# A change to a kernel

A Trainium2 kernel in raw Bass. Each change is traced through the code before it is run; then its result is given, and at the end why.

## The inputs

From the reference program:

~~~python
kernel_name = 'mk_seq_preln_d1_jaxref_r8_7c46b5'
~~~

The reference program's inputs, by name, type and shape:

~~~text
L0_attn_x: float32 [1, 2048, 128]
L0_attn_Wq: float32 [128, 128]
L0_attn_Wkv: float32 [256, 128]
L0_attn_Wo: float32 [128, 128]
L0_ffn_w_gate: float32 [352, 128]
L0_ffn_w_up: float32 [352, 128]
L0_ffn_w_down: float32 [128, 352]
~~~

## The kernel

This version passes the check below.

~~~python
from contextlib import ExitStack
import concourse.bass as bass
from concourse import mybir
F32 = mybir.dt.float32
BF16 = mybir.dt.bfloat16
I32 = mybir.dt.int32
U32 = mybir.dt.uint32
ALU = mybir.AluOpType
ACT = mybir.ActivationFunctionType
AX_X = mybir.AxisListType.X
P = 128
N, D = 2048, 128
HEADS, DH = 16, 8
INNER = 352
CHUNK = 512
TILES = CHUNK // P
CHUNKS = N // CHUNK
QUAD = 4
QUADS = HEADS // QUAD
BLOCK = 16
XB = D // BLOCK
HB = INNER // BLOCK
LN_EPS = 1e-5
DEN_EPS = 1e-8
MASKED = -3.0e38
Q_PARTS = (0, 0, 1, 1, 0, 2)
K_PARTS = (0, 1, 0, 1, 2, 0)
MAX_ROW = DH * len(Q_PARTS)
SCORE_RING = 3
PROB_RING = 3
PROB_BANK = SCORE_RING
ACC_BANK = 6
SHARED_BANK = 7
P_RING = 14
GROUP = 2
GROUPS = TILES // GROUP
GW = GROUP * P
HALF = INNER // 2
MAX_WAIT = 8
OUT_WAIT = 3
SHARED_GAP = 2
URGENT = 4
SETUP_BY = 0.55
FFN_RATE = (1.0, 0.52, 0.52, 0.52)
Q_BUFS = 3
PV_LAG = 2
MARGIN = 4096
EXPONENT = 0x7F800000
ROUND_BASE = 1.5 * 2.0 ** 22
TIE_DOWN = 1.0 - 2.0 ** -22
W_ROWS = 88
W_TILES = 2 * INNER // W_ROWS
W_JOBS = W_TILES // 2
Q_STEPS = 10
POOL_STEPS = (7, 8)
DOWN_TILES = ((0, 128), (128, 128), (256, 96))
def make_plan():
    units = [(c, g) for c in range(CHUNKS) for g in range(QUADS)]
    scores, score_end, cost = [], [], 0
    for u, (c, g) in enumerate(units):
        for t in range(TILES):
            for h in range(QUAD):
                for kg in range(c + 1):
                    w = CHUNK if kg < c else (t + 1) * P
                    cost += w
                    scores.append((("score", u, c, g, t, h, kg, w), cost))
        score_end.append(cost)
    probs, prob_start, pcost = [], [], 0
    for u, (c, g) in enumerate(units):
        prob_start.append(pcost)
        last = TILES * (c + 1)
        for kt in range(last):
            off = max(0, kt - TILES * c) * P
            pcost += QUAD * (CHUNK - off)
            probs.append((u, c, g, kt, off, kt == last - 1, pcost))
    prob_start.append(pcost)
    def score_target(p):
        for u in range(len(units)):
            if p < prob_start[u + 1]:
                a = score_end[u] + MARGIN
                b = (score_end[u + 1] if u + 1 < len(units) else score_end[u]) + MARGIN
                return a + (b - a) * (p - prob_start[u]) / (prob_start[u + 1] - prob_start[u])
        return cost + MARGIN
    setup = {c: [("ln_stats", c), ("ln_rstd", c)] + [("clear", c, g) for g in range(QUADS)] + [("ln_norm", c), ("x_T", c), ("proj_q", c), ("proj_k", c),
                 ("rest_1", c, 0), ("part_2", c, 0), ("part_3", c, 0), ("spread", c, 0),
                 ("rest_1", c, 1), ("part_2", c, 1), ("part_3", c, 1), ("spread", c, 1), ("proj_v", c)]
             for c in range(CHUNKS)}
    def quant(*jobs):
        return [("quant", job, i) for i in range(Q_STEPS) for job in jobs]
    weights = quant(("w", 0), ("w", 1)) + quant(("w", 2), ("w", 3)) + [("w_T", 0), ("w_T", 1)]
    weights += quant(("wd", 0), ("wd", 1)) + [("wd_T",)]
    def gate_up(c, t):
        return [("gate_up", c, t, 0), ("h_mul", c, t, 0), ("gate_up", c, t, 1), ("h_mul", c, t, 1)]
    def ffn(c):
        s = [(k, c, n) for k in ("attn_T", "out_proj", "f_stats", "f_rstd", "f_norm") for n in range(GROUPS)]
        s += quant(*[("x", c, n) for n in range(GROUPS)]) + [("f_T", c, n) for n in range(GROUPS)]
        for t in range(0, TILES, 2):
            s += gate_up(c, t) + gate_up(c, t + 1) + quant(("h", c, t), ("h", c, t + 1))
            s += [("h_T", c, t), ("down", c, t), ("h_T", c, t + 1), ("down", c, t + 1)]
        return s
    plan = []
    scores_at = [0, 0]
    later = []
    queues = {"setup": [], "ffn": []}
    credit = {"setup": 0.0, "ffn": 0.0}
    since_shared = [0]
    def place_scores(target):
        while scores_at[0] < len(scores) and scores_at[1] < target:
            step, total = scores[scores_at[0]]
            if step[3:7] == (0, 0, 0, 0) and step[2] > 0:
                place_all("setup")
            plan.append(step)
            scores_at[:] = scores_at[0] + 1, total
            if scores_at[0] == len(scores) or scores[scores_at[0]][0][1] != step[1]:
                plan.append(("max", *step[1:4]))
                later.append([MAX_WAIT, ("max_T", *step[1:4])])
    def place_all(name):
        plan.extend(queues[name])
        queues[name].clear()
    def between(rate):
        since_shared[0] += 1
        for e in later:
            e[0] -= 1
        ripe = [e for e in later if e[0] <= 0]
        for e in ripe:
            if e[1][0] not in SHARED_USERS or since_shared[0] >= SHARED_GAP or e[0] < -URGENT:
                later.remove(e)
                if e[1][0] == "ffn_starts":
                    queues["ffn"] += ffn(e[1][1])
                    continue
                plan.append(e[1])
                if e[1][0] in SHARED_USERS:
                    since_shared[0] = 0
                    return
        for name in ("setup", "ffn"):
            credit[name] = min(credit[name] + rate[name], 4)
            while queues[name] and credit[name] >= 1:
                if queues[name][0][0] in SHARED_USERS and since_shared[0] < SHARED_GAP:
                    break
                step = queues[name].pop(0)
                plan.append(step)
                credit[name] -= 1
                if step[0] in SHARED_USERS:
                    since_shared[0] = 0
                    break
    def place_pv():
        v = waiting.pop(0)
        plan.append(("pv", *v))
        if v[-1]:
            u, c, g = v[:3]
            plan.append(("acc", u, c, g))
            later.append([OUT_WAIT, ("out_T", u, c, g)])
            later.append([OUT_WAIT + 2, ("attn_norm", u, c, g)])
            if g == QUADS - 1 and c < CHUNKS - 1:
                later.append([OUT_WAIT + 4, ("ffn_starts", c)])
    plan += setup[0]
    waiting = []
    place_scores(score_target(0))
    for u, c, g, kt, off, is_last, end in probs:
        if kt == 0:
            if g == 0:
                if c == 0:
                    queues["ffn"] += weights
                rate = {"setup": 0, "ffn": FFN_RATE[c]}
                if c + 1 < CHUNKS:
                    queues["setup"] += setup[c + 1]
                    rate["setup"] = len(setup[c + 1]) / (SETUP_BY * QUADS * QUAD * TILES * (c + 1))
            for e in [e for e in later if e[1][0] == "max_T" and e[1][1] <= u]:
                later.remove(e)
                plan.append(e[1])
        start = score_target(end - QUAD * (CHUNK - off))
        for h in range(QUAD):
            plan.append(("prob", u, c, g, kt, off, h))
            place_scores(start + (score_target(end) - start) * (h + 1) / QUAD)
            if h == 1 and len(waiting) >= PV_LAG:
                place_pv()
            between(rate)
        waiting.append((u, c, g, kt, off, is_last))
    while waiting:
        place_pv()
    place_all("ffn")
    plan += [e[1] for e in later] + ffn(CHUNKS - 1)
    return plan
SHARED_USERS = {"x_T", "proj_q", "proj_k", "proj_v", "max_T", "out_T", "attn_T", "out_proj",
                "f_T", "gate_up", "h_T", "down", "w_T", "wd_T"}
DRAINED_BY = {"out_T": "attn_norm", "gate_up": "h_mul"}
def share_banks(steps):
    plan, use_of, drains, holder, moved = [], {}, [0] * 8, [None] * 8, set()
    early = None
    scores_left = sum(s[0] == "score" for s in steps)
    started, turn = False, 0
    for step in steps:
        if step in moved:
            continue
        if step[0] in SHARED_USERS:
            banks = (SHARED_BANK,) if started and scores_left else (SHARED_BANK, *range(SCORE_RING))
            turn += 1
            b = banks[turn % len(banks)]
            if holder[b]:
                moved.add(holder[b])
                plan.append(holder[b])
            holder[b] = (DRAINED_BY[step[0]], *step[1:]) if step[0] in DRAINED_BY else None
            use_of[step] = (len(use_of), b, drains[b])
            drains[b] += 1
        elif step[0] == "score":
            if not started:
                early = set(use_of), list(drains)
            started = True
            scores_left -= 1
        holder = [None if x == step else x for x in holder]
        plan.append(step)
    return plan, use_of, *early
def bass_preln_attention_fp4_ffn(nc, x, wq_t, wk_t, wv_t, wo_t, w_gate, w_up, w_down, out):
    plan, use_of, before_scores, early_drains = share_banks(make_plan())
    score_users = range(SCORE_RING)
    score_no = {s: i for i, s in enumerate(s for s in plan if s[0] == "score")}
    prob_no = {s[1:]: i for i, s in enumerate(s for s in plan if s[0] == "prob")}
    step_done, done_by = {}, {"vec": 0, "pool": 0}
    jobs = []
    for s in plan:
        if s[0] == "quant":
            job, i = s[1:]
            eng = "pool" if i in POOL_STEPS and job[0] in "xh" and job[1] < CHUNKS - 1 else "vec"
            done_by[eng] += 1
            step_done[job, i] = (eng, done_by[eng])
            if i == 0:
                jobs.append(job)
    pv_no = {s: i for i, s in enumerate(s for s in plan if s[0] == "pv")}
    last_score = {}
    for s, i in score_no.items():
        last_score[s[1]] = i + 1
    probs_until = {s[1]: i + 1 for s, i in prob_no.items()}
    last_pv = {s[1]: i + 1 for s, i in pv_no.items()}
    diag_no = {}
    for s in prob_no:
        _, c, _, kt, _, _ = s
        if kt >= TILES * c:
            diag_no[s] = len(diag_no) + 1
    max_T = {s[1]: s for s in plan if s[0] == "max_T"}
    out_T = {s[1]: s for s in plan if s[0] == "out_T"}
    pv_user = {}
    for s, n in pv_no.items():
        _, u, c, g, kt, off, _ = s
        for h in range(QUAD):
            pv_user[prob_no[(u, c, g, kt, off, h)]] = n
    with ExitStack() as ctx:
        def sb(name, shape, dt):
            return ctx.enter_context(nc.sbuf_tensor(name, shape, dt))
        def psum(name, shape, dt):
            return ctx.enter_context(nc.psum_tensor(name, shape, dt))
        def sem(name):
            return ctx.enter_context(nc.semaphore(name))
        QP = sb("QP", [P, 2, HEADS, CHUNK], BF16)
        KP = sb("KP", [P, HEADS, N], BF16)
        V1 = sb("V1", [P, N // P, HEADS, DH + 1], F32)
        probs = sb("probs", [P, P_RING, CHUNK], F32)
        x_sb = sb("x_sb", [P, 2, TILES, D], F32)
        wqk = sb("wqk", [P, 2, D], F32)
        wv = sb("wv", [P, D], F32)
        wo = sb("wo", [P, D], F32)
        wgu_in = sb("wgu_in", [W_ROWS, W_TILES, D], F32)
        wd_in = sb("wd_in", [P, INNER], F32)
        wgu_T = sb("wgu_T", [P, 2 * INNER], F32)
        wd_T = sb("wd_T", [P, len(DOWN_TILES), P], F32)
        ident = sb("ident", [P, P], F32)
        ident_b = sb("ident_b", [P, P], BF16)
        mask_b = sb("mask_b", [P, P], BF16)
        minus_half = sb("minus_half", [P, TILES], F32)
        stats = sb("stats", [P, TILES, 6], F32)
        mean_var = sb("mean_var", [P, TILES, 2], F32)
        var_eps = sb("var_eps", [P, TILES], F32)
        rstd = sb("rstd", [P, TILES], F32)
        xn = sb("xn", [P, TILES, D], F32)
        xn_T = sb("xn_T", [P, CHUNK], F32)
        qk_full = sb("qk_full", [P, 2, CHUNK], F32)
        qk_rest = sb("qk_rest", [P, 2, CHUNK], F32)
        parts = sb("parts", [P, 2, 3, CHUNK], BF16)
        part_max = sb("part_max", [P, 2, TILES, QUAD, CHUNKS], F32)
        neg_max = sb("neg_max", [P, 2, TILES, QUAD], F32)
        neg_rest = sb("neg_rest", [P, 2, TILES, QUAD], F32)
        neg_parts = sb("neg_parts", [P, 2, TILES, 3, QUAD], BF16)
        neg_row = sb("neg_row", [3 * QUAD, 2, CHUNK], BF16)
        acc_sb = sb("acc_sb", [P, CHUNK], F32)
        den = sb("den", [P, TILES, QUAD], F32)
        rden = sb("rden", [P, TILES, QUAD], F32)
        attn = sb("attn", [P, 2, TILES, D], F32)
        attn_T = sb("attn_T", [P, 2, GW], F32)
        x1 = sb("x1", [P, 2, GROUP, D], F32)
        f_stats = sb("f_stats", [P, 2, GROUP, 6], F32)
        f_mean_var = sb("f_mean_var", [P, 2, GROUP, 2], F32)
        f_var_eps = sb("f_var_eps", [P, 2, GROUP], F32)
        f_rstd = sb("f_rstd", [P, 2, GROUP], F32)
        fx = sb("fx", [P, 2, GW], F32)
        q_a = sb("q_a", [P, Q_BUFS, INNER], F32)
        q_m = sb("q_m", [P, Q_BUFS, INNER], F32)
        q_scale = sb("q_scale", [P, Q_BUFS, 3, HB], F32)
        fxq_T = sb("fxq_T", [P, 2, GW], F32)
        th = sb("th", [P, 2, INNER], F32)
        hg = sb("hg", [P, 2, INNER], F32)
        hq_T = sb("hq_T", [P, 2, len(DOWN_TILES), P], F32)
        y_sb = sb("y_sb", [P, 2, D], F32)
        ps = psum("ps", [P, 8, CHUNK], F32)
        x_loaded = [sem(f"x_loaded{b}") for b in range(2)]
        w_loaded = sem("w_loaded")
        wf_loaded = sem("wf_loaded")
        idents_ready = sem("idents_ready")
        ops_cleared = [sem(f"ops_cleared{op}") for op in range(2)]
        v_cleared = sem("v_cleared")
        pool_chain = sem("pool_chain")
        stats_done, means_done, rstd_done, xn_done = sem("stats_done"), sem("means_done"), sem("rstd_done"), sem("xn_done")
        shared_filled = sem("shared_filled")
        shared_drained = {b: sem(f"shared_drained{b}") for b in (*range(SCORE_RING), SHARED_BANK)}
        rest_done, part2_done, part3_done = sem("rest_done"), sem("part2_done"), sem("part3_done")
        qk_spread = sem("qk_spread")
        score_filled, score_reduced = sem("score_filled"), sem("score_reduced")
        neg_max_done, neg_parts_done, neg_spread = sem("neg_max_done"), sem("neg_parts_done"), sem("neg_spread")
        prob_filled, prob_done, diag_masked = sem("prob_filled"), sem("prob_done"), sem("diag_masked")
        acc_cleared = sem("acc_cleared")
        pv_done, acc_drained = sem("pv_done"), sem("acc_drained")
        den_done, rden_done = sem("den_done"), sem("rden_done")
        f_stats_done, f_means_done, f_rstd_done, f_norm_done = (
            sem("f_stats_done"), sem("f_means_done"), sem("f_rstd_done"), sem("f_norm_done"))
        quant_done = {"vec": sem("quant_done_vec"), "pool": sem("quant_done_pool")}
        tanh_done = sem("tanh_done")
        silu_done = sem("silu_done")
        y_stored = [sem(f"y_stored{b}") for b in range(2)]
        def filled(step):
            return use_of[step][0] + 1
        def wait_drained(eng, step):
            _, b, before = use_of[step]
            eng.wait_ge(shared_drained[b], before + 1)
        def wait_quant(eng, job, i=Q_STEPS - 1):
            by, n = step_done[job, i]
            eng.wait_ge(quant_done[by], n)
        def blocks(ap):
            return ap.rearrange("p (b k) -> p b k", k=BLOCK)
        def quant_views(job):
            if job[0] == "w":
                data, rows = wgu_in[:, 2 * job[1]:2 * job[1] + 2].rearrange("p r k -> p (r k)"), W_ROWS
            elif job[0] == "wd":
                data, rows = wd_in[:, job[1] * HALF:(job[1] + 1) * HALF], P
            elif job[0] == "x":
                data, rows = fx[:, job[2]], P
            else:
                data, rows = hg[:, job[2] % 2], P
            n, k = data.shape[-1], jobs.index(job) % Q_BUFS
            small = [q_scale[0:rows, k, j, 0:n // BLOCK] for j in range(3)]
            return data, q_a[0:rows, k, 0:n], q_m[0:rows, k, 0:n], small, rows, n // BLOCK
        x_view = x.rearrange("(c t p) d -> c p t d", t=TILES, p=P)
        out_view = out.rearrange("(c t p) d -> c t p d", t=TILES, p=P)
        def split(eng, unit, step):
            kind, c, op = step
            if kind == "rest_1":
                wait_drained(eng, ("proj_q" if op == 0 else "proj_k", c))
                if c > 0:
                    eng.wait_ge(part3_done, 2 * (c - 1) + op + 1)
                unit.tensor_tensor(qk_rest[:, op], qk_full[:, op], parts[:, op, 0], ALU.subtract).then_inc(rest_done, 1)
            else:
                eng.wait_ge(part2_done, 2 * c + op + 1)
                unit.tensor_tensor(parts[:, op, 2], qk_rest[:, op], parts[:, op, 1],
                                   ALU.subtract).then_inc(part3_done, 1)
        def quantise(eng, unit, job, i):
            data, a, m, (amax, scale, inv), rows, nb = quant_views(job)
            def per_block(ap):
                return ap.unsqueeze(2).broadcast_to([rows, nb, BLOCK])
            done = quant_done[step_done[job, i][0]]
            if i > 0:
                wait_quant(eng, job, i - 1)
            else:
                j = jobs.index(job)
                if j >= Q_BUFS:
                    wait_quant(eng, jobs[j - Q_BUFS])
                if job[0] in ("w", "wd"):
                    eng.wait_ge(wf_loaded, 48)
                elif job[0] == "x":
                    eng.wait_ge(f_norm_done, GROUP * (GROUPS * job[1] + job[2] + 1))
                else:
                    for half in range(2):
                        wait_drained(eng, ("gate_up", *job[1:], half))
            if i == 0:
                ins = unit.tensor_reduce(amax, blocks(data), AX_X, ALU.max, apply_absolute_value=True)
            elif i == 1:
                ins = unit.tensor_scalar(scale, amax, 1.0 / 6.0, 1e-12, ALU.mult, ALU.max)
            elif i == 2:
                ins = unit.reciprocal(inv, scale)
            elif i == 3:
                ins = unit.tensor_scalar(amax, inv, TIE_DOWN, None, ALU.mult)
            elif i == 4:
                ins = unit.tensor_tensor(blocks(a), blocks(data), per_block(amax), ALU.mult)
            elif i == 5:
                ins = unit.tensor_scalar(m.bitcast(I32), a.bitcast(I32), EXPONENT, None, ALU.bitwise_and)
            elif i == 6:
                ins = unit.tensor_scalar(m, m, 1.0, ROUND_BASE, ALU.max, ALU.mult)
            elif i == 7:
                ins = unit.tensor_tensor(a, a, m, ALU.add)
            elif i == 8:
                ins = unit.tensor_tensor(a, a, m, ALU.subtract)
            else:
                ins = unit.tensor_tensor(blocks(data), blocks(a), per_block(scale), ALU.mult)
            ins.then_inc(done, 1)
        block = ctx.enter_context(nc.Block())
        @block.sync
        def _(sp):
            sp.dma_start(x_sb[:, 0], x_view[0]).then_inc(x_loaded[0], 16)
            sp.dma_start(wqk[:, 0], wq_t).then_inc(w_loaded, 16)
            sp.dma_start(wqk[:, 1], wk_t).then_inc(w_loaded, 16)
            sp.dma_start(wv[:], wv_t).then_inc(w_loaded, 16)
            sp.dma_start(wo[:], wo_t).then_inc(w_loaded, 16)
            half = W_TILES // 2
            sp.dma_start(wgu_in[:, 0:half], w_gate.rearrange("(r p) k -> p r k", p=W_ROWS)).then_inc(wf_loaded, 16)
            sp.dma_start(wgu_in[:, half:], w_up.rearrange("(r p) k -> p r k", p=W_ROWS)).then_inc(wf_loaded, 16)
            sp.dma_start(wd_in[:], w_down).then_inc(wf_loaded, 16)
            stored = 0
            for step in plan:
                if step[0] == "ln_stats" and step[1] > 0:
                    c = step[1]
                    sp.wait_ge(xn_done, TILES * c)
                    sp.dma_start(x_sb[:, 0], x_view[c]).then_inc(x_loaded[0], 16)
                elif step[0] == "attn_T" and step[2] == 0:
                    c = step[1]
                    if c > 0:
                        wait_drained(sp, ("out_proj", c - 1, 0))
                        wait_drained(sp, ("out_proj", c - 1, 1))
                    sp.dma_start(x_sb[:, 1], x_view[c]).then_inc(x_loaded[1], 16)
                elif step[0] == "spread":
                    _, c, op = step
                    sp.wait_ge(part3_done, 2 * c + op + 1)
                    sp.wait_ge(ops_cleared[op], QUADS * (c + 1))
                    dst, which = ((QP[:, c % 2], Q_PARTS), (KP[:, :, c * CHUNK:(c + 1) * CHUNK], K_PARTS))[op]
                    for r, part in enumerate(which):
                        sp.dma_start(dst[DH * r:DH * r + DH, :, :], parts[:, op, part, :]).then_inc(qk_spread, 16)
                elif step[0] == "max_T":
                    _, u, c, g = step
                    wait_drained(sp, step)
                    sp.dma_start(QP[MAX_ROW:MAX_ROW + 3, c % 2, g * QUAD:(g + 1) * QUAD, :],
                                 neg_row[:, u % 2, :]).then_inc(neg_spread, 16)
                elif step[0] == "down":
                    _, c, t = step
                    wait_drained(sp, step)
                    sp.dma_start(out_view[c, t], y_sb[:, stored % 2]).then_inc(y_stored[stored % 2], 16)
                    stored += 1
            for b in range(2):
                sp.wait_ge(y_stored[b], 16 * (stored // 2))
        SPREADS = 16 * (len(Q_PARTS) + len(K_PARTS))
        @block.gpsimd
        def _(pool):
            chain = [0]
            def link(ins):
                chain[0] += 1
                ins.then_inc(pool_chain, 1)
                return chain[0]
            def clear(c, g):
                heads = slice(g * QUAD, (g + 1) * QUAD)
                if c >= 2:
                    pool.wait_ge(prob_filled, probs_until[c - 2])
                nc.gpsimd.memset(QP[:, c % 2, heads].bitcast(U32), 0).then_inc(ops_cleared[0], 1)
                nc.gpsimd.memset(KP[:, heads, c * CHUNK:(c + 1) * CHUNK].bitcast(U32),
                                 0x3F803F80).then_inc(ops_cleared[1], 1)
                nc.gpsimd.memset(V1[:, c * TILES + g, :, DH:DH + 1], 1.0).then_inc(v_cleared, 1)
            nc.gpsimd.memset(minus_half[:], -0.5)
            a = link(nc.gpsimd.memset(ident[:], 0.0))
            b = link(nc.gpsimd.memset(mask_b[:], 0.0))
            pool.wait_ge(pool_chain, a)
            a = link(nc.gpsimd.affine_select(out=ident[:], in_=ident[:], compare_op=ALU.not_equal, fill=1.0, base=0,
                                             pattern=[[-1, P]], channel_multiplier=1))
            pool.wait_ge(pool_chain, b)
            nc.gpsimd.affine_select(out=mask_b[:], in_=mask_b[:], compare_op=ALU.is_ge, fill=MASKED, base=0,
                                    pattern=[[-1, P]], channel_multiplier=1).then_inc(idents_ready, 1)
            pool.wait_ge(pool_chain, a)
            nc.gpsimd.tensor_copy(ident_b[:], ident[:]).then_inc(idents_ready, 1)
            for step in plan:
                kind = step[0]
                if kind == "ln_rstd":
                    c = step[1]
                    pool.wait_ge(means_done, TILES * (c + 1))
                    n = link(nc.gpsimd.tensor_scalar(var_eps[:], mean_var[:, :, 1], LN_EPS, None, ALU.add))
                    pool.wait_ge(pool_chain, n)
                    if c > 0:
                        pool.wait_ge(xn_done, TILES * c)
                    nc.gpsimd.tensor_tensor(rstd[:], var_eps[:], minus_half[:], ALU.pow).then_inc(rstd_done, 1)
                elif kind == "f_rstd":
                    _, c, n = step
                    k = GROUPS * c + n
                    pool.wait_ge(f_means_done, GROUP * (k + 1))
                    j = link(nc.gpsimd.tensor_scalar(f_var_eps[:, k % 2], f_mean_var[:, k % 2, :, 1], LN_EPS, None, ALU.add))
                    pool.wait_ge(pool_chain, j)
                    if k >= 2:
                        pool.wait_ge(f_norm_done, GROUP * (k - 1))
                    nc.gpsimd.tensor_tensor(f_rstd[:, k % 2], f_var_eps[:, k % 2], minus_half[:, 0:GROUP],
                                            ALU.pow).then_inc(f_rstd_done, 1)
                elif kind == "clear":
                    clear(step[1], step[2])
                elif kind in ("rest_1", "part_3") and step[1] > 0:
                    split(pool, nc.gpsimd, step)
                elif kind == "quant" and step_done[step[1:]][0] == "pool":
                    quantise(pool, nc.gpsimd, *step[1:])
                elif kind == "max":
                    _, u, c, g = step
                    b = u % 2
                    pool.wait_ge(neg_max_done, u + 1)
                    if u >= 2:
                        pool.wait_ge(shared_filled, filled(max_T[u - 2]))
                    n = link(nc.gpsimd.tensor_copy(neg_parts[:, b, :, 0, :], neg_max[:, b]))
                    pool.wait_ge(pool_chain, n)
                    n = link(nc.gpsimd.tensor_tensor(neg_rest[:, b], neg_max[:, b], neg_parts[:, b, :, 0, :], ALU.subtract))
                    pool.wait_ge(pool_chain, n)
                    n = link(nc.gpsimd.tensor_copy(neg_parts[:, b, :, 1, :], neg_rest[:, b]))
                    pool.wait_ge(pool_chain, n)
                    nc.gpsimd.tensor_tensor(neg_parts[:, b, :, 2, :], neg_rest[:, b], neg_parts[:, b, :, 1, :],
                                            ALU.subtract).then_inc(neg_parts_done, 1)
                elif kind == "prob" and step[4] >= TILES * step[2]:
                    _, u, c, g, kt, off, h = step
                    i = prob_no[step[1:]]
                    pool.wait_ge(prob_done, i + 1)
                    tile = probs[:, i % P_RING, off:off + P]
                    nc.gpsimd.affine_select(out=tile, in_=tile, compare_op=ALU.is_ge, fill=0.0, base=0,
                                            pattern=[[1, P]], channel_multiplier=-1).then_inc(diag_masked, 1)
        @block.scalar
        def _(act):
            for step in plan:
                kind = step[0]
                if kind == "prob":
                    _, u, c, g, kt, off, h = step
                    i = prob_no[step[1:]]
                    act.wait_ge(prob_filled, i + 1)
                    if i >= P_RING:
                        act.wait_ge(pv_done, pv_user[i - P_RING] + 1)
                    nc.scalar.activation(probs[:, i % P_RING, off:], ps[:, PROB_BANK + i % PROB_RING, off:],
                                         ACT.Exp).then_inc(prob_done, 1)
                elif kind == "acc":
                    _, u, c, g = step
                    act.wait_ge(pv_done, last_pv[u])
                    if u > 0:
                        act.wait_ge(shared_filled, filled(out_T[u - 1]))
                    nc.scalar.copy(acc_sb[:], ps[:, ACC_BANK]).then_inc(acc_drained, 1)
                elif kind in ("x_T", "proj_q", "proj_k", "proj_v", "max_T", "attn_T", "f_T", "h_T", "w_T", "wd_T"):
                    _, b, _ = use_of[step]
                    src = ps[:, b, :]
                    act.wait_ge(shared_filled, filled(step))
                    if kind == "x_T":
                        if step[1] > 0:
                            act.wait_ge(shared_filled, filled(("proj_v", step[1] - 1)))
                        last = nc.scalar.copy(xn_T[:], src)
                    elif kind in ("proj_q", "proj_k"):
                        c, op = step[1], int(kind == "proj_k")
                        if c > 0:
                            act.wait_ge(qk_spread, SPREADS * c)
                        scale = DH ** -0.5 if op == 0 else 1.0
                        nc.scalar.activation(qk_full[:, op], src, ACT.Copy, scale=scale)
                        last = nc.scalar.activation(parts[:, op, 0], src, ACT.Copy, scale=scale)
                    elif kind == "proj_v":
                        c = step[1]
                        last = nc.scalar.copy(V1[:, c * TILES:(c + 1) * TILES, :, 0:DH],
                                              src.rearrange("p (t h d) -> p t h d", t=TILES, d=DH))
                    elif kind == "max_T":
                        u = step[1]
                        if u >= 2:
                            act.wait_ge(neg_spread, 16 * (u - 1))
                        last = nc.scalar.copy(neg_row[:, u % 2, :], ps[0:3 * QUAD, b, :].bitcast(BF16)[:, 0:CHUNK])
                    elif kind == "attn_T":
                        k = GROUPS * step[1] + step[2]
                        if k >= 2:
                            act.wait_ge(shared_filled, filled(("out_proj", step[1] - 1, step[2])))
                        last = nc.scalar.copy(attn_T[:, k % 2], src[:, 0:GW])
                    elif kind == "f_T":
                        k = GROUPS * step[1] + step[2]
                        if k >= 2:
                            act.wait_ge(shared_filled, filled(("gate_up", step[1] - 1, GROUP * step[2] + GROUP - 1, 1)))
                        last = nc.scalar.copy(fxq_T[:, k % 2], src[:, 0:GW])
                    elif kind == "h_T":
                        _, c, t = step
                        before = ("down", c, t - 2) if t >= 2 else ("down", c - 1, t + 2)
                        if before in use_of:
                            act.wait_ge(shared_filled, filled(before))
                        nc.scalar.copy(hq_T[:, t % 2, 0:2], src[:, 0:2 * P].rearrange("p (a b) -> p a b", a=2))
                        last = nc.scalar.copy(hq_T[0:96, t % 2, 2], ps[0:96, b, 2 * P:3 * P])
                    elif kind == "w_T":
                        last = nc.scalar.copy(wgu_T[:, step[1] * INNER:(step[1] + 1) * INNER], src[:, 0:INNER])
                    elif kind == "wd_T":
                        nc.scalar.copy(wd_T[:, 0:2], src[:, 0:2 * P].rearrange("p (a b) -> p a b", a=2))
                        last = nc.scalar.copy(wd_T[0:96, 2], ps[0:96, b, 2 * P:3 * P])
                    last.then_inc(shared_drained[b], 1)
                elif kind == "part_2":
                    _, c, op = step
                    act.wait_ge(rest_done, 2 * c + op + 1)
                    nc.scalar.copy(parts[:, op, 1], qk_rest[:, op]).then_inc(part2_done, 1)
                elif kind == "gate_up":
                    _, c, t, s = step
                    n = c * TILES + t
                    _, b, _ = use_of[step]
                    act.wait_ge(shared_filled, filled(step))
                    if n >= 2:
                        act.wait_ge(silu_done, 2 * (n - 1))
                    nc.scalar.activation(th[:, n % 2, s * HALF:(s + 1) * HALF], ps[:, b, 0:HALF], ACT.Tanh,
                                         scale=0.5).then_inc(tanh_done, 1)
        @block.vector
        def _(vec):
            nc.vector.memset(ps[:, ACC_BANK], 0.0).then_inc(acc_cleared, 1)
            stored = 0
            for step in plan:
                kind = step[0]
                if kind == "score":
                    _, u, c, g, t, h, kg, w = step
                    i = score_no[step]
                    vec.wait_ge(score_filled, i + 1)
                    nc.vector.tensor_reduce(part_max[:, u % 2, t, h, kg:kg + 1], ps[:, i % SCORE_RING, 0:w],
                                            AX_X, ALU.max).then_inc(score_reduced, 1)
                elif kind == "max":
                    _, u, c, g = step
                    vec.wait_ge(score_reduced, last_score[u])
                    if u >= 2:
                        vec.wait_ge(neg_parts_done, u - 1)
                    nc.vector.tensor_reduce(neg_max[:, u % 2], part_max[:, u % 2, :, :, 0:c + 1], AX_X, ALU.max,
                                            negate=True).then_inc(neg_max_done, 1)
                elif kind == "ln_stats":
                    c = step[1]
                    vec.wait_ge(x_loaded[0], 16 * (c + 1))
                    for t in range(TILES):
                        nc.vector.bn_stats(stats[:, t], x_sb[:, 0, t]).then_inc(stats_done, 1)
                    vec.wait_ge(stats_done, TILES * (c + 1))
                    for t in range(TILES):
                        nc.vector.bn_aggr(mean_var[:, t], stats[:, t]).then_inc(means_done, 1)
                elif kind == "ln_norm":
                    c = step[1]
                    vec.wait_ge(rstd_done, c + 1)
                    if c > 0:
                        vec.wait_ge(shared_filled, filled(("x_T", c - 1)))
                    for t in range(TILES):
                        nc.vector.tensor_scalar(xn[:, t], x_sb[:, 0, t], mean_var[:, t, 0:1], rstd[:, t:t + 1],
                                                ALU.subtract, ALU.mult).then_inc(xn_done, 1)
                elif kind in ("rest_1", "part_3") and step[1] == 0:
                    split(vec, nc.vector, step)
                elif kind == "attn_norm":
                    _, u, c, g = step
                    tr = ("out_T", u, c, g)
                    _, b, _ = use_of[tr]
                    vec.wait_ge(shared_filled, filled(tr))
                    heads = ps[:, b, :].rearrange("p (t h r) -> p t h r", t=TILES, h=QUAD)
                    nc.vector.tensor_scalar(den[:], heads[:, :, :, DH], DEN_EPS, None, ALU.add).then_inc(den_done, 1)
                    vec.wait_ge(den_done, u + 1)
                    nc.vector.reciprocal(rden[:], den[:]).then_inc(rden_done, 1)
                    vec.wait_ge(rden_done, u + 1)
                    if g == 0 and c >= 2:
                        vec.wait_ge(shared_filled, filled(("attn_T", c - 2, GROUPS - 1)))
                    nc.vector.tensor_tensor(
                        attn[:, c % 2, :, g * QUAD * DH:(g + 1) * QUAD * DH].rearrange("p t (h d) -> p t h d", d=DH),
                        heads[:, :, :, 0:DH], rden[:].unsqueeze(3).broadcast_to([P, TILES, QUAD, DH]),
                        ALU.mult).then_inc(shared_drained[b], 1)
                elif kind == "out_proj":
                    _, c, n = step
                    k = GROUPS * c + n
                    _, b, _ = use_of[step]
                    vec.wait_ge(shared_filled, filled(step))
                    vec.wait_ge(x_loaded[1], 16 * (c + 1))
                    if k >= 2:
                        wait_drained(vec, ("down", c - 1, GROUP * n + GROUP - 1))
                    nc.vector.tensor_tensor(x1[:, k % 2], ps[:, b, 0:GW].rearrange("p (t d) -> p t d", d=D),
                                            x_sb[:, 1, GROUP * n:GROUP * (n + 1)], ALU.add).then_inc(shared_drained[b], 1)
                elif kind == "f_stats":
                    _, c, n = step
                    k = GROUPS * c + n
                    wait_drained(vec, ("out_proj", c, n))
                    for t in range(GROUP):
                        nc.vector.bn_stats(f_stats[:, k % 2, t], x1[:, k % 2, t]).then_inc(f_stats_done, 1)
                    vec.wait_ge(f_stats_done, GROUP * (k + 1))
                    for t in range(GROUP):
                        nc.vector.bn_aggr(f_mean_var[:, k % 2, t], f_stats[:, k % 2, t]).then_inc(f_means_done, 1)
                elif kind == "f_norm":
                    _, c, n = step
                    k = GROUPS * c + n
                    vec.wait_ge(f_rstd_done, k + 1)
                    if k >= 2:
                        vec.wait_ge(shared_filled, filled(("f_T", c - 1, n)))
                    for t in range(GROUP):
                        nc.vector.tensor_scalar(fx[:, k % 2, t * D:(t + 1) * D], x1[:, k % 2, t],
                                                f_mean_var[:, k % 2, t, 0:1], f_rstd[:, k % 2, t:t + 1],
                                                ALU.subtract, ALU.mult).then_inc(f_norm_done, 1)
                elif kind == "quant" and step_done[step[1:]][0] == "vec":
                    quantise(vec, nc.vector, *step[1:])
                elif kind == "h_mul":
                    _, c, t, s = step
                    n = c * TILES + t
                    gu = ("gate_up", c, t, s)
                    _, b, before = use_of[gu]
                    half = slice(s * HALF, (s + 1) * HALF)
                    vec.wait_ge(tanh_done, 2 * n + s + 1)
                    nc.vector.scalar_tensor_tensor(out=th[:, n % 2, half], in0=th[:, n % 2, half], scalar=1.0,
                                                   in1=ps[:, b, 0:HALF], op0=ALU.add, op1=ALU.mult).then_inc(silu_done, 1)
                    vec.wait_ge(silu_done, 2 * n + s + 1)
                    if n >= 2:
                        last = ("h_T", c, t - 2) if t >= 2 else ("h_T", c - 1, t + 2)
                        vec.wait_ge(shared_filled, filled(last))
                    nc.vector.scalar_tensor_tensor(out=hg[:, n % 2, half], in0=th[:, n % 2, half], scalar=0.5,
                                                   in1=ps[:, b, HALF:INNER], op0=ALU.mult,
                                                   op1=ALU.mult).then_inc(shared_drained[b], 1)
                elif kind == "down":
                    _, c, t = step
                    _, b, _ = use_of[step]
                    vec.wait_ge(shared_filled, filled(step))
                    if stored >= 2:
                        vec.wait_ge(y_stored[stored % 2], 16 * (stored // 2))
                    nc.vector.tensor_tensor(y_sb[:, stored % 2], ps[:, b, 0:D], x1[:, (GROUPS * c + t // GROUP) % 2, t % GROUP],
                                            ALU.add).then_inc(shared_drained[b], 1)
                    stored += 1
        @block.tensor
        def _(pe):
            def take(step):
                _, b, before = use_of[step]
                if before:
                    pe.wait_ge(shared_drained[b], before)
                if b in score_users and step not in before_scores:
                    pe.wait_ge(score_reduced, len(score_no))
                return b
            pe.wait_ge(idents_ready, 2)
            for step in plan:
                kind = step[0]
                if kind == "score":
                    _, u, c, g, t, h, kg, w = step
                    i = score_no[step]
                    head, slot = g * QUAD + h, i % SCORE_RING
                    if g == 0 and t == 0 and h == 0 and kg == 0:
                        pe.wait_ge(qk_spread, SPREADS * (c + 1))
                    if i >= SCORE_RING:
                        pe.wait_ge(score_reduced, i - SCORE_RING + 1)
                    elif early_drains[slot]:
                        pe.wait_ge(shared_drained[slot], early_drains[slot])
                    mm = pe.matmul(ps[:, slot, 0:w], QP[:, c % 2, head, t * P:(t + 1) * P],
                                   KP[:, head, kg * CHUNK:kg * CHUNK + w], start=True, stop=True)
                    if kg == c:
                        mm = pe.matmul(ps[:, slot, w - P:w], ident_b[:], mask_b[:], start=False, stop=True,
                                       skip_group_check=True)
                    mm.then_inc(score_filled, 1)
                elif kind == "prob":
                    _, u, c, g, kt, off, h = step
                    i = prob_no[step[1:]]
                    head, slot = g * QUAD + h, PROB_BANK + i % PROB_RING
                    if kt == 0 and h == 0:
                        pe.wait_ge(neg_spread, 16 * (u + 1))
                    if i >= PROB_RING:
                        pe.wait_ge(prob_done, i - PROB_RING + 1)
                    pe.matmul(ps[:, slot, off:], KP[:, head, kt * P:(kt + 1) * P],
                              QP[:, c % 2, head, off:], start=True, stop=True).then_inc(prob_filled, 1)
                elif kind == "pv":
                    _, u, c, g, kt, off, is_last = step
                    i = prob_no[(u, c, g, kt, off, QUAD - 1)]
                    pe.wait_ge(prob_done, i + 1)
                    if kt >= TILES * c:
                        pe.wait_ge(diag_masked, diag_no[(u, c, g, kt, off, QUAD - 1)])
                    if kt == 0:
                        if g == 0:
                            wait_drained(pe, ("proj_v", c))
                            pe.wait_ge(v_cleared, QUADS * (c + 1))
                        if u == 0:
                            pe.wait_ge(acc_cleared, 1)
                        else:
                            pe.wait_ge(acc_drained, u)
                    for h in range(QUAD):
                        j = prob_no[(u, c, g, kt, off, h)]
                        mm = pe.matmul(ps[32 * h:32 * h + DH + 1, ACC_BANK, off:], V1[:, kt, g * QUAD + h, :],
                                       probs[:, j % P_RING, off:], start=(kt == 0), stop=is_last,
                                       skip_group_check=True)
                    mm.then_inc(pv_done, 1)
                elif kind in SHARED_USERS:
                    b = take(step)
                    bank = ps[:, b]
                    if kind == "x_T":
                        pe.wait_ge(xn_done, TILES * (step[1] + 1))
                        for t in range(TILES):
                            mm = pe.transpose(bank[:, t * P:(t + 1) * P], xn[:, t], ident[:])
                    elif kind in ("proj_q", "proj_k"):
                        c = step[1]
                        wait_drained(pe, ("x_T", c))
                        if c == 0:
                            pe.wait_ge(w_loaded, 64)
                        mm = pe.matmul(bank, wqk[:, int(kind == "proj_k")], xn_T[:], start=True, stop=True)
                    elif kind == "proj_v":
                        for t in range(TILES):
                            mm = pe.matmul(bank[:, t * P:(t + 1) * P], xn_T[:, t * P:(t + 1) * P], wv[:],
                                           start=True, stop=True)
                    elif kind == "max_T":
                        u = step[1]
                        pe.wait_ge(neg_parts_done, u + 1)
                        rows = ps[0:3 * QUAD, b].bitcast(BF16)
                        for t in range(TILES):
                            mm = pe.transpose(rows[:, t * P:(t + 1) * P],
                                              neg_parts[:, u % 2, t].rearrange("p a h -> p (a h)"), ident_b[:])
                    elif kind == "out_T":
                        pe.wait_ge(acc_drained, step[1] + 1)
                        for t in range(TILES):
                            mm = pe.transpose(bank[:, t * P:(t + 1) * P], acc_sb[:, t * P:(t + 1) * P], ident[:])
                    elif kind == "attn_T":
                        _, c, n = step
                        for g in range(QUADS):
                            wait_drained(pe, out_T[c * QUADS + g])
                        for t in range(GROUP):
                            mm = pe.transpose(bank[:, t * P:(t + 1) * P], attn[:, c % 2, GROUP * n + t], ident[:])
                    elif kind == "out_proj":
                        _, c, n = step
                        wait_drained(pe, ("attn_T", c, n))
                        k = (GROUPS * c + n) % 2
                        for t in range(GROUP):
                            mm = pe.matmul(bank[:, t * P:(t + 1) * P], attn_T[:, k, t * P:(t + 1) * P], wo[:],
                                           start=True, stop=True)
                    elif kind == "f_T":
                        _, c, n = step
                        wait_quant(pe, ("x", c, n))
                        for t in range(GROUP):
                            mm = pe.transpose(bank[:, t * P:(t + 1) * P],
                                              fx[:, (GROUPS * c + n) % 2, t * P:(t + 1) * P], ident[:])
                    elif kind == "gate_up":
                        _, c, t, s = step
                        n = t // GROUP
                        wait_drained(pe, ("f_T", c, n))
                        if (c, t, s) == (0, 0, 0):
                            wait_drained(pe, ("w_T", 0))
                            wait_drained(pe, ("w_T", 1))
                        tokens = fxq_T[:, (GROUPS * c + n) % 2, (t % GROUP) * P:(t % GROUP + 1) * P]
                        for k in range(2):
                            w0 = k * INNER + s * HALF
                            mm = pe.matmul(bank[:, k * HALF:(k + 1) * HALF], tokens, wgu_T[:, w0:w0 + HALF],
                                           start=True, stop=True)
                    elif kind == "h_T":
                        _, c, t = step
                        wait_quant(pe, ("h", c, t))
                        for j, (k0, kn) in enumerate(DOWN_TILES):
                            mm = pe.transpose(ps[0:kn, b, j * P:(j + 1) * P], hg[:, t % 2, k0:k0 + kn], ident[:])
                    elif kind == "down":
                        _, c, t = step
                        wait_drained(pe, ("h_T", c, t))
                        if (c, t) == (0, 0):
                            wait_drained(pe, ("wd_T",))
                        for j, (k0, kn) in enumerate(DOWN_TILES):
                            mm = pe.matmul(bank[:, 0:D], hq_T[0:kn, t % 2, j], wd_T[0:kn, j], start=(j == 0),
                                           stop=(j == len(DOWN_TILES) - 1))
                    elif kind == "w_T":
                        half = INNER // W_ROWS
                        for r in range(W_JOBS):
                            wait_quant(pe, ("w", r))
                        for r in range(half):
                            mm = pe.transpose(bank[:, r * W_ROWS:(r + 1) * W_ROWS], wgu_in[:, step[1] * half + r],
                                              ident[0:W_ROWS, 0:W_ROWS])
                    elif kind == "wd_T":
                        for r in range(2):
                            wait_quant(pe, ("wd", r))
                        for j, (k0, kn) in enumerate(DOWN_TILES):
                            mm = pe.transpose(ps[0:kn, b, j * P:(j + 1) * P], wd_in[:, k0:k0 + kn], ident[:])
                    mm.then_inc(shared_filled, 1)
def kernel(L0_attn_x, L0_attn_Wq, L0_attn_Wkv, L0_attn_Wo, L0_ffn_w_gate, L0_ffn_w_up, L0_ffn_w_down):
    import numpy as np
    import concourse.bacc as bacc
    from concourse import mybir as mb
    from concourse.bass_utils import run_bass_kernel_spmd
    def by_input(w):
        return np.ascontiguousarray(np.asarray(w).T)
    def dims_first(w):
        return np.ascontiguousarray(np.asarray(w).reshape(HEADS, DH, D).transpose(2, 1, 0).reshape(D, D))
    wkv = np.asarray(L0_attn_Wkv)
    arrays = {
        "x": np.ascontiguousarray(np.asarray(L0_attn_x).reshape(N, D)),
        "wq_t": dims_first(L0_attn_Wq),
        "wk_t": dims_first(wkv[:D]),
        "wv_t": by_input(wkv[D:]),
        "wo_t": by_input(L0_attn_Wo),
        "w_gate": np.ascontiguousarray(L0_ffn_w_gate),
        "w_up": np.ascontiguousarray(L0_ffn_w_up),
        "w_down": np.ascontiguousarray(L0_ffn_w_down),
    }
    nc = bacc.Bacc("TRN2", target_bir_lowering=False, num_devices=1)
    args = [nc.dram_tensor(n, a.shape, mb.dt.from_np(a.dtype), kind="ExternalInput").ap() for n, a in arrays.items()]
    out = nc.dram_tensor("out", (N, D), mb.dt.float32, kind="ExternalOutput").ap()
    bass_preln_attention_fp4_ffn(nc, *args, out)
    r = run_bass_kernel_spmd(nc, [arrays], core_ids=[0])
    return r.results[0]["out"].reshape(1, N, D)
~~~

## The check

Each version is built for the chip and then run in the instruction-level simulator with its race detector on. The run must end, and the outputs must be finite and agree with the reference within bounds. A version can fail by a data race, a semaphore race, a deadlock, NaN or inf, wrong values, a read of memory that it has not written, or a refusal by the build. The simulator fills memory that was never written with NaN and refuses most reads of bytes that still belong to an earlier tile.

## Change 1, to the kernel above

~~~diff
--- before.py
+++ after.py
@@ -38,10 +38,10 @@
 HALF = INNER // 2
 MAX_WAIT = 8
 OUT_WAIT = 3
-SHARED_GAP = 2
-URGENT = 4
-SETUP_BY = 0.55
-FFN_RATE = (1.0, 0.52, 0.52, 0.52)
+SHARED_GAP = 3
+URGENT = 6
+SETUP_BY = 0.7
+FFN_RATE = (1.0, 0.52, 0.65, 0.57)
 Q_BUFS = 3
 PV_LAG = 2
 MARGIN = 4096
~~~

### Trace

1. The diff has one hunk, constants only:
- `SHARED_GAP` 2→3: spacing of shared-bank users in `between`.
- `URGENT` 4→6: lateness that overrides the gap.
- `SETUP_BY` 0.55→0.7: setup rate.
- `FFN_RATE` for c=2 and c=3: 0.52→0.65 and 0.57.

No shape or buffer changes. The order of `plan` changes, and with it bank 7, `shared_filled`, `shared_drained[7]` and `den_done`.

2. `SETUP_BY`. `setup[1]` has 19 steps: x_T is 8th, proj_q 9th, proj_k 10th. For c=0 the rate is 19/(0.7·64)=0.424 per call. Does the slower setup miss the next chunk's scores? `if step[3:7] == (0, 0, 0, 0) and step[2] > 0: place_all("setup")` flushes the remainder first. That closes.

3. `SHARED_GAP`. `acc` appends `[OUT_WAIT, ("out_T",...)]` and `[OUT_WAIT + 2, ("attn_norm",...)]`. Only SHARED_USERS wait for the gap; attn_norm goes out once its count is 0. Can attn_norm overtake its out_T? With `PV_LAG` 2, acc of unit 0 is placed in unit 1 at kt=1, h=1, iteration 5. Decrements begin in that same iteration, so out_T ripens at 7 and attn_norm at 9.

4. Where is max_T(2)? In unit 1 (c=0) the score target after iteration 0 is exactly score_end−512. The test `< target` is strict, so the last score of unit 2 goes in at iteration 1. max_T(2) then has 8 decrements and ripens at iteration 8, ahead of out_T(0) in `later`.

5. Setup in those iterations. max_T(0) is placed directly at kt=0. max_T(1) is placed in unit 0, iteration 8, and its `return` skips one credit. x_T needs 19 credits (19·0.424=8.06), which gives call index 19, unit 1 iteration 3. proj_q needs 22 (9.33), iteration 6, where since_shared is 3, so it is placed. The ffn queue is still on the first 40 quant steps, which use no shared bank.

6. By hand from there:
- Iteration 7: since_shared=1, out_T ripe but held.
- Iteration 8: 2, max_T and out_T held.
- Iteration 9: 3, max_T(2) is placed first and returns.
- Iteration 10: 1. out_T has count −3, not below −6, and is held; attn_norm has count −1 and is appended.
- Iteration 12: 3, out_T is placed.

So attn_norm(0) precedes out_T(0). Under the old constants x_T, proj_q and proj_k are done by about iteration 3, out_T goes at 7 and max_T at 9, so the order held.

7. `share_banks` on that order. The early attn_norm is appended while no holder names it. out_T then sets `holder[b]` to attn_norm(0) on bank 7. The next shared user, proj_k (its credit is ready, gap met at iteration 15), runs `moved.add(holder[b]); plan.append(holder[b])`. attn_norm(0) is now in the plan twice. `moved` suppresses later copies only, not the one already emitted.

8. Does the first copy deadlock? VectorE waits for out_T's `shared_filled`. Between the two, TensorE meets probs and one score: targets 3584 and 3712 into unit 3 add one 512-wide score at iteration 12. Its wait is `i - SCORE_RING + 1`, reductions that precede attn_norm. acc and max_T drain on ScalarE. TensorE reaches out_T, so no hang here.

9. The first copy finishes and increments `shared_drained[7]`, which is all proj_k's `take` waits for. proj_k may then write bank 7. The second attn_norm finds `shared_filled` already met and reads `heads` from bank 7, with nothing ordering that against proj_k's matmul. The Trainium skill's PSUM page says two engines on one bank and quadrant at once is a collision that hardware does not arbitrate.

10. Further in the second copy: `vec.wait_ge(den_done, u + 1)` asks for 1, already reached, so `reciprocal` reads `den` with no effective wait on the new write; likewise `rden`. The Trainium skill's VectorE page states that the DRAIN does not make a same-engine read-after-write safe. That is an unordered access on every schedule.

11. The extra `shared_drained[7]` increment also shifts all later counts, so a later user can take bank 7 before its drain: a semaphore race follows too. The `URGENT` rise only lengthens holds. `FFN_RATE` acts later, in chunks 2 and 3.

12. Ranking: the duplicated attn_norm of unit 0 gives unordered accesses to bank 7, `den` and `rden` first; miscounted drains, or a hang in a later unit, come after. The forecast is a data race.

Verdict before the run: it fails with a data race (chance of passing: 4 in 100).

### Result

The version failed with a data race.

~~~text
PsumBankConflict: PSUM bank conflict (core 0): DVE READ(ps) and the earlier PE WRITE(ps) both use PSUM bank 7, partitions 0-31, and nothing orders them: the earlier instruction is PE instruction #212 and engine DVE is only synchronized with PE instructions through #204.
Prior Instruction I-6089 :  PE Matmult wait:S[shared_drained7]>=4 out=[dt.float32@ps_set+3584:[[4096, 128], [1, 512]]] in=[dt.float32@xn_T_set:[[512, 128], [1, 512]], dt.float32@wqk_set+128:[[256, 128], [1, 128]]] start_tensor_calc=True stop_tensor_calc=True tile_size=(128, 128) tile_position=(0, 0)  update:S[shared_filled]++1
Current Instruction I-3598 : DVE TensorScalarPtr wait:S[shared_filled]>=10 out=[dt.float32@den_set:[[16, 128], [1, 16]]] in=[dt.float32@ps_set+3592:[[4096, 128], [32, 16]], 0.00000001] op0=AluOpType.add reverse0=False op1=AluOpType.bypass reverse1=False apply_transpose=False is_tensor_scalar_addr=False is_scalar_tensor_tensor=False is_tensor_tensor_scan=False negate_second_output=False  update:S[den_done]++1
~~~

## Trying a fix

Steps 6, 7 and 9 found it: attn_norm precedes out_T and is duplicated. VectorE's I-3598 is the second copy, waiting for `shared_filled` 10; TensorE's I-6089, proj_k, passed `shared_drained7` 4 through the first copy's increment. The repair must hold attn_norm while its out_T is in `later`.

~~~diff
--- before.py
+++ after.py
@@ -124,4 +124,6 @@
         ripe = [e for e in later if e[0] <= 0]
         for e in ripe:
+            if e[1][0] == "attn_norm" and any(o[1] == ("out_T", *e[1][1:]) for o in later):
+                continue
             if e[1][0] not in SHARED_USERS or since_shared[0] >= SHARED_GAP or e[0] < -URGENT:
                 later.remove(e)
~~~

Each attn_norm now follows its out_T, so `share_banks` can move it but not duplicate it, and one drain matches one use. The four constants stay. out_T remains ahead of a ripe ffn_starts' attn_T, and even the URGENT delay ends before the next acc. The remaining risk is another order dependence, such as the setup remainder flushed before a chunk's scores; its waits still follow plan order, so a pass is likely. Chance of passing: 88 in 100.

The patched version passed the check.

The run confirms that the plan order was the fault; the patched version was not run on a chip. The cause misreads "`shared_drained7` 4": that wait is proj_k's `wait_drained(pe, ("x_T", c))`. Its `take` waits for 7, which the first copy's increment completes. The patch cures the fault and keeps the change, though attn_norm may be placed later. `share_banks` could still re-emit an early step, and ffn_starts keeps its own countdown.

## Why change 1 failed

The rule, from the message and the Trainium skill's PSUM page, is that two engines on one bank and quadrant need ordering. In the passing kernel's planner nothing placed attn_norm after its out_T by rule. For unit 0 the smaller gap and the earlier setup together, which placed out_T before max_T(2), kept that order. A chip can be harmed: that page reports collision errors and wrong reads.

The trace in hindsight. The forecast before the run of change 1 was right, and steps 6 and 7 decided it. The out_T of unit 0 is the tenth shared use, as step 6's order gives. From #204 to #212 also fits if only PE matmuls and transposes count: three probs, four pv matmuls, then proj_k.

Step 5 is false in "x_T needs 19 credits" and "proj_q needs 22": they need 8 and 9 credits, reached after 19 and 22 counted calls. Its iterations 3 and 6 stand.

The result settles the doubt about a hang before out_T. The unordered `den` and `rden` reads of step 10 and the shifted drain counts of step 11 were not shown by a run; both come from the duplicate, which the patched version's plan does not contain.

To carry over. When a change retunes a static scheduler's spacing or rates, check that a consumer step with its own countdown cannot be placed before its held producer, and that a pass which moves steps does not re-emit one already placed.
